# A change to a kernel

A Trainium2 kernel in raw Bass. Each change is traced through the code before it is run; then its result is given, and at the end why.

## The inputs

From the reference program:

~~~python
kernel_name = 'mk_cond_resid_d2_seqx_r4_64bf8c'
~~~

The reference program's inputs, by name, type and shape:

~~~text
x: float32 [16, 256, 512]
cond_2048: float32 [16, 512]
L0_cond_W_emb: float32 [512, 1024]
L0_cond_b_emb: float32 [1024]
L0_cond_g_norm: float32 [512]
L0_cond_W_qkv: float32 [512, 1536]
L0_cond_g_q: float32 [32]
L0_cond_g_k: float32 [32]
L0_cond_W_out: float32 [512, 512]
L1_cond_W_ih: float32 [512, 1536]
L1_cond_W_hh: float32 [512, 1536]
L1_cond_b_ih: float32 [1536]
L1_cond_b_hh: float32 [1536]
~~~

## The kernel

This version passes the check below. Parts that the changes do not touch are left out, as marked.

~~~python
from contextlib import ExitStack
import concourse.bass as bass
from concourse import mybir
F32 = mybir.dt.float32
F32R = mybir.dt.float32r
BF16 = mybir.dt.bfloat16
ALU = mybir.AluOpType
ACT = mybir.ActivationFunctionType
AXX = mybir.AxisListType.X
NB = 16
T = 256
D = 512
NH = 16
DH = 32
KC = 4
ST = 8
NT = T // ST
NU = NB * 8
EPS = 1e-6
ADDR = 16512
SPACE = 212832
PASS = [("rows", 1, 0), ("rows", 1, 1)]
for _b in range(NB):
# ... lines 24 to 28 left out
    if _n < NB:
        PASS += [("turn", _n, 0, 1), ("project", _n, 0, 0), ("turn", _n, 1, 1), ("project", _n, 1, 0), ("turn", _n, 0, 0),
                 ("project", _n, 0, 2), ("turn", _n, 1, 0), ("project", _n, 1, 2)]
    if _m < NB:
        PASS += [("rows", _m, 0), ("rows", _m, 1)]
    PASS += [("out", _b, 0)]
BANK = {p: (7, 3)[k % 2] for k, p in enumerate(PASS)}
# ... lines 36 to 55 stand in the diff
        base = [ADDR]
        def sb(name, shape, dt=F32):
            n = 2 if dt == BF16 else 4
            for k in shape[1:]:
                n *= k
            h = nc.alloc_sbuf_tensor_at(name, shape, dt, offset=base[0])
            base[0] += (n + 31) // 32 * 32
            assert base[0] <= ADDR + SPACE, name
            return h[:]
        ident = sb("ident", [128, 128])
# ... lines 66 to 81 left out
        bias = sb("bias", [128, 3 * D])
        a_w = base[0]
        wqh = sb("wqh", [128, KC, 3 * D], F32R)
        wql = sb("wql", [128, KC, 3 * D], F32R)
        a_st = base[0]
        st = [(sb(f"kst{e}", [128, 4, 2, KC, 128], F32R), sb(f"qst{e}", [128, 4, 2, KC, 128], F32R)) for e in range(2)]
        a_kh = base[0]
        kh, kl, qh, ql = (sb(n, [128, 2, KC, 128], F32R) for n in ("kh", "kl", "qh", "ql"))
        a_xf = base[0]
        xf = sb("xf", [128, 2, T])
        a_xh = base[0]
        xh = sb("xh", [128, KC, T], F32R)
        xl = sb("xl", [128, KC, T], F32R)
        a_xb = base[0]
        xb = sb("xb", [128, 2, D])
        raw = sb("raw", [128, 2, D])
        a_wo = base[0]
        wo_h = sb("wo_h", [128, KC, D], F32R)
        a_wl = base[0]
        wo_l = sb("wo_l", [128, KC, D], F32R)
        oh = sb("oh", [128, KC, T], F32R)
        ol = sb("ol", [128, KC, T], F32R)
        xres = sb("xres", [128, D])
        x1s = sb("x1s", [128, D])
        V = sb("V", [128, 2, 2, D])
        a_sq = base[0]
        sq = sb("sq", [128, 2, D])
        a_P = base[0]
        P = sb("P", [128, 2, 4, T])
        PT = sb("PT", [128, 4, 2, 128])
        base[0] = a_st
# ... lines 113 to 118 left out
        E = sb("E", [128, NB])
        assert base[0] <= a_kh
        base[0] = a_P
        bhh = sb("bhh", [128, 3 * D])
        base[0] = a_wl
        wout = sb("wout", [128, KC, D])
        base[0] = a_w
        whh = sb("whh", [128, KC, 3 * D])
        wih_h = sb("wih_h", [128, KC, 3 * D], F32R)
        assert base[0] <= a_st
        wst = sb("wst", [128, KC, 3 * D])
        base[0] = a_st
        wih_l = sb("wih_l", [128, KC, 3 * D], F32R)
        x1h, x1l = (sb(n, [128, 2, KC, 128], F32R) for n in ("x1h", "x1l"))
# ... lines 133 to 162 stand in the diff
        base[0] = a_sq
        hG = sb("hG", [128, 2, 128])
        hT = sb("hT", [128, 128])
        x1n1 = sb("x1n1", [128, D])
        x1n = [x1n0, x1n1]
        assert base[0] <= a_P
        ps = ctx.enter_context(nc.psum_tensor("ps", [128, 8, 512], F32))
        pS = [ps[:, k, :].rearrange("p (j t) -> p j t", t=T) for k in range(3)]
        pP = ps[:, 4:6, :].rearrange("p a (j k t) -> p (a j) k t", j=2, k=2)
        pO = [ps[:, 6, 128 * e:128 * e + 128] for e in range(2)]
        pR = [ps[:, 6, 256 + 128 * e:384 + 128 * e] for e in range(2)]
        pM = ps[:, 7, :]
        F = [ps[:, 3, :], ps[:, 4, :], ps[:, 5, :]]
        pss = ps[:, 6, 0:2 * KC * NB].rearrange("p (m b) -> p m b", b=NB)
        whg = whh.rearrange("p c (g n) -> p c g n", g=3)
        def sem(name):
            return ctx.enter_context(nc.semaphore(name))
        s_x, s_xr, s_lc, s_lwe, s_lwo, s_bl = (sem(n) for n in ("x", "xres", "consts", "wemb", "wout", "biases"))
        s_lw = {g: sem(f"wqkv{g}") for g in range(3)}
        s_id, s_cT, s_cTs, s_cp, s_cd, s_ca, s_ss, s_aff, s_ws, s_wsd, s_woh, s_wi, s_bias = (
            sem(n) for n in ("ident", "cond_turned", "cond_kept", "cond_proj", "cond_low", "cond_high", "ss", "aff", "wq_high",
                             "wq_low", "wo_high", "wo_low", "bias_sum"))
        s_ssx, s_rx, s_xs, s_xT, s_xn, s_xh, s_xlo = (
            sem(n) for n in ("x_squares", "x_rsqrt", "x_scaled", "x_turned", "x_affine", "x_high", "x_low"))
        s_qkv, s_sq, s_red, s_rq, s_nrm, s_qT, s_qTs, s_kTs, s_kst, s_qst, s_v = (
            sem(n) for n in ("projected", "squared", "reduced", "rsqrt", "normed", "turned", "q_parts", "k_parts",
                             "k_stacked", "q_stacked", "v_kept"))
        s_S, s_mx, s_ex, s_ri, s_rb, s_P, s_pa, s_pd, s_rT, s_pv, s_rc, s_o, s_oh, s_ol, s_op = (
            sem(n) for n in ("scores", "maxima", "exps", "recips", "recips_wide", "p_turned", "p_low", "p_high", "recips_turned",
                             "pv", "recips_kept", "o", "o_high", "o_low", "out_proj"))
# ... lines 193 to 203 stand in the diff
            sem(n) for n in ("rz", "rn", "pre_n", "n", "parts_h", "h", "h_turned", "og"))
# ... lines 205 to 211 stand in the diff
            x_v = xscr.rearrange("(t s) b d -> t (s b) d", s=ST)
            x_j = xscr.rearrange("(t s) b (j f) -> t j b s f", s=ST, j=4)
            def load_x(b):
# ... lines 215 to 217 left out
            def stack(b, g):
                if b:
                    emptied(sp, ("turn", b, 1, g))
# ... lines 221 to 240 left out
            def x1_there(tt):
                sp.wait_ge(s_xo[tt // (NT // 2)], 16 * NB)
            def load_x1(tt):
                x1_there(tt)
                if tt >= 2:
# ... lines 246 to 280 stand in the diff
            sp.dma_start(vnat[8:12, :], g_norm.rearrange("(c p) -> c p", p=128)).then_inc(s_lc, 16)
            for j in range(4):
                sp.dma_start(vnat[12:13, 32 * j:32 * j + 32], g_q.rearrange("(o p) -> o p", o=1)).then_inc(s_lc, 16)
# ... lines 284 to 289 left out
            sp.dma_start(bias, b_ih.rearrange("(o n) -> o n", o=1).to_broadcast([128, 3 * D])).then_inc(s_bl, 16)
            sp.dma_start(bhh, b_hh.rearrange("(o n) -> o n", o=1).to_broadcast([128, 3 * D])).then_inc(s_bl, 16)
# ... lines 292 to 294 left out
            for b in range(NB):
# ... lines 296 to 306 left out
                if n < NB:
                    stack(n, 1)
                    stack(n, 0)
# ... lines 310 to 319 stand in the diff
                    load_x1(1)
                    load_gx(0)
                    load_x1(2)
# ... lines 323 to 325 left out
                if m == NB:
                    sp.wait_ge(s_kst, 256 * NB)
                    sp.wait_ge(s_qst, 256 * NB)
                    sp.wait_ge(s_qkv, 6 * NB)
# ... lines 330 to 336 stand in the diff
                        sp.dma_start(hG[32 * j:32 * j + 16, 1, :], cond[:, 128 * j:128 * j + 128]).then_inc(s_b0, 16)
                    for j in range(4):
                        w = W_hh[128 * j:128 * j + 128, :].rearrange("(c f) n -> f c n", c=KC)
                        sp.dma_start(whh[32 * j:32 * j + 32, :, 0:D], w[:, :, 2 * D:3 * D]).then_inc(s_lwh, 16)
                        sp.dma_start(whh[32 * j:32 * j + 32, :, D:3 * D], w[:, :, 0:2 * D]).then_inc(s_lwh, 16)
            o_v = out.rearrange("b (t s) (j f) -> t j b s f", s=ST, j=4)
            stored = 0
            for t in range(T):
                tt, s = t // ST, t % ST
# ... lines 346 to 355 stand in the diff
                            if pt < 2 or t > ST * (pt - 1) - 1:
                                load_g(pt)
                if s == ST - 1:
                    sp.wait_ge(s_og, t + 1)
                    for j in range(4):
                        sp.dma_start(o_v[tt, j], outG[32 * j:32 * j + 16, tt % 2, :, :]).then_inc(s_out[tt % 2], 16)
                    if tt + 2 <= stored:
# ... lines 363 to 369 stand in the diff
            def bank_free(piece):
                if EMPTIED[piece] > 1:
                    pe.wait_ge(s_ev[BANK[piece]], EMPTIED[piece] - 1)
# ... lines 373 to 376 left out
            def x_transpose(b, half, bank):
                v = ps[:, bank, :].rearrange("p (c t) -> p c t", c=2)
                pe.wait_ge(s_xs, 2 * b + 2)
                for k in range(2):
                    for i in range(2):
                        c = 2 * half + k
                        last = pe.transpose(v[:, k, 128 * i:128 * i + 128], xb[:, i, 128 * c:128 * c + 128], ident)
                last.then_inc(s_xT, 1)
            def project(b, i, g, bank):
                pB = ps[:, bank, :]
                m = slice(128 * i, 128 * i + 128)
                n = slice(g * D, (g + 1) * D)
# ... lines 389 to 391 left out
                for c in range(KC):
                    for k, (xp, wp) in enumerate(((xh, wqh), (xl, wqh), (xh, wql))):
                        last = pe.matmul(pB, xp[:, c, m], wp[:, c, n], start=(c == 0 and k == 0), stop=(c == KC - 1 and k == 2))
                last.then_inc(s_qkv, 1)
            def turn(b, i, g, bank):
                r = i
                v = ps[:, bank, :].rearrange("p (c t) -> p c t", c=KC)
                pe.wait_ge(s_nrm, nth(b, i, g) + 1)
                for c in range(KC):
                    last = pe.transpose(v[:, c, :], raw[:, r, 128 * c:128 * c + 128], ident)
                last.then_inc(s_qT, 1)
            def scores(U, h):
                b, c, i = U // 8, U % 4, U % 8 // 4
                H = 2 * U + h
# ... lines 406 to 415 left out
                for j in range(2):
                    last = pe.matmul(pS[H % 3][:, j, :], qst[:, 2 * h + j, i, c, :], kst[:, 2 * h + j, :, c, :],
                                     start=True, stop=True)
                last.then_inc(s_S, 1)
            def turn_p(U):
                for j in range(4):
# ... lines 422 to 425 left out
                    for k in range(2):
                        last = pe.transpose(pP[:, j, k, :], P[:, U % 2, j, 128 * k:128 * k + 128], ident)
                    if j % 2:
                        last.then_inc(s_P, 1)
            def times_v(U):
                b, c = U // 8, U % 4
                e2 = U % 2
# ... lines 433 to 442 left out
                for k in range(2):
                    for j in range(4):
                        h = 4 * c + j
                        last = pe.matmul(pO[e2][32 * j:32 * j + 32, :], V[:, b % 2, k, 32 * h:32 * h + 32], PT[:, j, k, :],
                                         start=(k == 0), stop=(k == 1))
                last.then_inc(s_pv, 1)
# ... lines 449 to 451 left out
                pe.transpose(pR[e2], rB, ident).then_inc(s_rT, 1)
            def out_proj(b, i):
                bank = BANK["out", b, i]
                m = slice(128 * i, 128 * i + 128)
# ... lines 456 to 458 left out
                for c in range(KC):
                    for k, (op, wp) in enumerate(((oh, wo_h), (ol, wo_h), (oh, wo_l))):
                        last = pe.matmul(ps[:, bank, :], op[:, c, m], wp[:, c, :], start=(c == 0 and k == 0),
                                         stop=(c == KC - 1 and k == 2))
                last.then_inc(s_op, 1)
            def turn_x1(tt, bank):
                v = bank.rearrange("p (c t) -> p c t", c=KC)
                pe.wait_ge(s_xl[tt % 2], 16 * (tt // 2 + 1))
                if tt:
                    pe.wait_ge(s_1c, 2 * tt)
                for c in range(KC):
                    last = pe.transpose(v[:, c, :], x1n[tt % 2][:, 128 * c:128 * c + 128], ident)
                last.then_inc(s_1T, 1)
            pe.wait_ge(s_lc, 176)
            pe.wait_ge(s_id, 2)
            for c in range(KC):
                pe.transpose(pM[:, NB * c:NB * c + NB], cnat[:, 128 * c:128 * c + 128], ident[0:NB, 0:NB])
            pe.transpose(pM[:, 128:142], vnat, ident[0:14, 0:14]).then_inc(s_cT, 1)
            pe.wait_ge(s_cTs, 2)
            pe.wait_ge(s_lwe, 16)
            for h in range(2):
                for c in range(KC):
                    last = pe.matmul(ps[32 * c:32 * c + 32, 4 + h, :], condT[:, c, :], wemb[:, c, D * h:D * h + D],
                                     start=True, stop=True)
                last.then_inc(s_cp, 1)
            pe.wait_ge(s_cTs, 4)
            for m in range(2 * KC):
                if m % KC == 0:
                    pe.wait_ge((s_cd, s_ca)[m // KC], 1)
                last = pe.matmul(pss[:, m, :], V[:, 1, m // KC, 128 * (m % KC):128 * (m % KC) + 128], E, start=True, stop=True)
            last.then_inc(s_ss, 1)
# ... lines 490 to 495 left out
            turn(0, 0, 1, 0)
            turn(0, 1, 1, 1)
            for i in range(2):
# ... lines 499 to 501 left out
                turn(0, i, 0, i)
# ... lines 503 to 505 left out
            def passed(piece):
                kind, *a = piece
                bank_free(piece)
                if kind == "project":
                    project(*a, BANK[piece])
                elif kind == "turn":
                    turn(*a, BANK[piece])
                elif kind == "rows":
# ... lines 514 to 516 left out
            def first_gate(g):
                bank = (7, 3, 7)[g]
                if g == 0:
                    emptied(pe, ("out", NB - 1, 0))
                    pe.wait_ge(s_1c, 2)
                    pe.wait_ge(s_wsl, 3 * KC)
                elif g == 2:
                    pe.wait_ge(s_gb, 1)
                for c in range(KC):
                    for m, (xp, wp) in enumerate(((x1h, wih_h), (x1l, wih_h), (x1h, wih_l))):
                        last = pe.matmul(ps[:, bank, :], xp[:, 0, c, :], wp[:, c, g * D:(g + 1) * D],
                                         start=(c == 0 and m == 0), stop=(c == KC - 1 and m == 2))
                last.then_inc(s_g, 1)
            scores(0, 0)
            scores(0, 1)
            for U in range(NU):
# ... lines 533 to 536 left out
                if n < NB:
                    if u == 0:
                        passed(("project", n, 0, 1))
                    elif u == 2:
                        passed(("turn", n, 0, 1))
# ... lines 542 to 561 left out
                if n < NB:
                    if u == 0:
                        passed(("project", n, 1, 1))
                    elif u == 2:
                        passed(("turn", n, 1, 1))
                    elif u == 3:
                        passed(("turn", n, 0, 0))
                    elif u == 4:
                        passed(("turn", n, 1, 0))
# ... lines 571 to 575 left out
                if n == NB:
                    if u == 4:
                        passed(("out", b, 0))
                    elif u == 5:
                        emptied(pe, ("out", b - 1, 1))
                        turn_x1(0, ps[:, 3, :])
# ... lines 582 to 598 stand in the diff
                pe.wait_ge(s_pa, NU)
# ... lines 600 to 624 stand in the diff
                        last = pe.matmul(ps[32 * j:32 * j + 32, q, 0:192], hT[:, 32 * c:32 * c + 32],
                                         whg[:, c, :, 128 * j + 64 * q:128 * j + 64 * q + 64],
                                         start=False, stop=(c == KC - 1), skip_group_check=True)
                    if c == KC - 1:
                        last.then_inc(s_sum[q], 1)
# ... lines 630 to 641 stand in the diff
                v.wait_ge(s_rx, 2 * b + 2)
                for i in range(2):
                    v.tensor_scalar(xb[:, i, :], xb[:, i, :], rx[:, i:i + 1], None, ALU.mult).then_inc(s_xs, 1)
            def affine(b, half, bank):
                r = ps[:, bank, :].rearrange("p (c t) -> p c t", c=2)
# ... lines 647 to 651 left out
                for k in range(2):
                    c = 2 * half + k
                    done = v.tensor_scalar(xf[:, k, :], r[:, k, :], Aff[:, c, b:b + 1], Shf[:, c, b:b + 1], ALU.mult, ALU.add)
                done.then_inc(*((s_ev[bank], 1) if b else (s_xn, 1)))
            def squares(b, i, g):
# ... lines 657 to 660 left out
                v.tensor_reduce(ssq[:, i, :], sq[:, i, :].rearrange("p (h d) -> p h d", d=DH), AXX, ALU.add).then_inc(s_red, 1)
            def normalize(b, i, g):
                k = nth(b, i, g)
                rv = raw[:, i, :].rearrange("p (h d) -> p h d", d=DH)
                src = rv if b else ps[:, 2 + k, :].rearrange("p (h d) -> p h d", d=DH)
# ... lines 666 to 668 left out
                v.tensor_tensor(rv, src, rq[:, i, :].unsqueeze(2).to_broadcast([128, NH, DH]), ALU.mult).then_inc(s_nrm, 1)
            def parts(b, i, g, bank):
                r = ps[:, bank, :].rearrange("p (c t) -> p c t", c=KC)
# ... lines 672 to 674 left out
                if g == 0:
                    v.tensor_scalar(qh[:, i, :, :], r, gqs, None, ALU.mult).then_inc(s_qTs, 1)
                    v.wait_ge(s_qTs, 2 * b + i + 1)
                    low = v.scalar_tensor_tensor(out=ql[:, i, :, :], in0=r, scalar=gqs, in1=qh[:, i, :, :].bitcast(F32),
                                                 op0=ALU.mult, op1=ALU.subtract)
                else:
                    v.tensor_copy(kh[:, i, :, :], r).then_inc(s_kTs, 1)
                    v.wait_ge(s_kTs, 2 * b + i + 1)
                    low = v.tensor_tensor(kl[:, i, :, :], r, kh[:, i, :, :].bitcast(F32), ALU.subtract)
                low.then_inc(s_ev[bank] if b else s_low0[g], 1)
            def maxima(U, h):
                H = 2 * U + h
# ... lines 687 to 700 left out
            def low(U):
                c, i = U % 4, U % 8 // 4
                q = slice(128 * i, 128 * i + 128)
                v.wait_ge(s_oh, U + 1)
                v.tensor_tensor(ol[:, c, q], rTs[:, U % 2, :], oh[:, c, q].bitcast(F32), ALU.subtract).then_inc(s_ol, 1)
            def out_sum(b, i):
# ... lines 707 to 713 left out
                v.tensor_tensor(x1s, ps[:, BANK["out", b, i], :], xres, ALU.add).then_inc(s_ev[BANK["out", b, i]], 1)
            def wih_low(g, c):
                n = slice(g * D, (g + 1) * D)
                v.wait_ge(s_wsp, KC * g + c + 1)
                v.tensor_tensor(wih_l[:, c, n], wst[:, c, n], wih_h[:, c, n].bitcast(F32), ALU.subtract).then_inc(s_wsl, 1)
            def x1_low(tt, bank):
                r = bank.rearrange("p (c t) -> p c t", c=KC)
                v.wait_ge(s_1c, 2 * tt + 1)
                v.tensor_tensor(x1l[:, tt % 2, :, :], r, x1h[:, tt % 2, :, :].bitcast(F32), ALU.subtract).then_inc(s_1c, 1)
            def keep_gate(tt, g, bank):
                e2 = tt % 2
# ... lines 725 to 736 stand in the diff
            v.wait_ge(s_id, 3)
            v.tensor_copy(condT[:, :, 0:NB], pM[:, 0:KC * NB].rearrange("p (c b) -> p c b", c=KC)).then_inc(s_cTs, 1)
            v.tensor_tensor(E2, ident[:, 0:64].rearrange("p (a b) -> p a b", b=32)[:, :, 0:NB],
                            ident[:, 64:128].rearrange("p (a b) -> p a b", b=32)[:, :, 0:NB], ALU.add).then_inc(s_cTs, 1)
            v.wait_ge(s_cTs, 3)
            v.tensor_tensor(E, E2[:, 0, :], E2[:, 1, :], ALU.add).then_inc(s_cTs, 1)
            v.wait_ge(s_cp, 1)
            v.tensor_copy(V[:, 1, 0, :], ps[:, 4, :]).then_inc(s_cd, 1)
            v.wait_ge(s_ss, 1)
            v.wait_ge(s_cTs, 1)
            v.tensor_tensor(Aff, pss[:, 0:KC, :], vT[:, 0:KC].unsqueeze(2).to_broadcast([128, KC, NB]), ALU.add).then_inc(s_aff, 1)
            v.tensor_tensor(Shf, pss[:, KC:2 * KC, :], vT[:, KC:2 * KC].unsqueeze(2).to_broadcast([128, KC, NB]),
                            ALU.add).then_inc(s_aff, 1)
# ... lines 750 to 753 left out
            v.scalar_tensor_tensor(out=Aff, in0=Aff, scalar=1.0, in1=vT[:, 8:12].unsqueeze(2).to_broadcast([128, KC, NB]),
                                   op0=ALU.add, op1=ALU.mult).then_inc(s_aff, 1)
            for k, g in enumerate((1, 0, 2)):
                n = slice(g * D, (g + 1) * D)
                v.wait_ge(s_ws, k + 1)
                v.tensor_tensor(wql[:, :, n], wstage[:, :, n], wqh[:, :, n].bitcast(F32), ALU.subtract).then_inc(s_wsd, 1)
# ... lines 760 to 775 left out
            for c in range(KC):
                v.tensor_tensor(wout[:, c, 128 * c:128 * c + 128], wout[:, c, 128 * c:128 * c + 128], ident, ALU.add).then_inc(s_wi, 1)
            v.wait_ge(s_woh, 1)
            v.tensor_tensor(wo_l, wout, wo_h.bitcast(F32), ALU.subtract).then_inc(s_wi, 1)
            v.wait_ge(s_bl, 32)
            v.tensor_tensor(bias[:, 0:2 * D], bias[:, 0:2 * D], bhh[:, 0:2 * D], ALU.add).then_inc(s_bias, 1)
            maxima(0, 0)
            maxima(0, 1)
            for U in range(NU):
# ... lines 785 to 789 left out
                if n == NB and 0 <= k < 3 * KC:
                    wih_low(k // KC, k % KC)
                if u == 1 and b:
                    out_sum(b - 1, 1)
                if n < NB:
                    if u == 1:
                        normalize(n, 0, 1)
                    elif u == 2:
                        normalize(n, 1, 1)
                        parts(n, 0, 1, BANK["turn", n, 0, 1])
# ... lines 800 to 803 left out
                    elif u == 5 and m < NB:
                        x_scale(m)
                    elif u == 6:
# ... lines 807 to 818 stand in the diff
                    maxima(U + 1, 1)
                if n == NB and 0 <= k + 1 < 3 * KC:
                    wih_low((k + 1) // KC, (k + 1) % KC)
                if n < NB:
                    if u == 0:
                        squares(n, 0, 1)
                    elif u == 2:
                        squares(n, 0, 0)
                        parts(n, 1, 1, BANK["turn", n, 1, 1])
                    elif u == 3:
                        squares(n, 1, 0)
                        parts(n, 0, 0, BANK["turn", n, 0, 0])
                    elif u == 4:
                        parts(n, 1, 0, BANK["turn", n, 1, 0])
                elif u == 2:
                    v.wait_ge(s_b0, 64)
                    v.transpose(hT, hG[:, 1, :]).then_inc(s_hc, 1)
                elif u == 6:
                    keep_gate(0, 0, ps[:, 7, :])
# ... lines 838 to 846 left out
                v.tensor_copy(rB.rearrange("p (j d) -> p j d", j=4),
                              rinv[:, U % 2, :].unsqueeze(2).to_broadcast([128, 4, DH])).then_inc(s_rb, 1)
# ... lines 849 to 854 left out
                if n == NB and 0 <= k + 2 < 3 * KC:
                    wih_low((k + 2) // KC, (k + 2) % KC)
# ... lines 857 to 862 left out
                elif n == NB and u == 5:
                    x1_low(0, ps[:, 3, :])
                elif n == NB and u == 6:
                    keep_gate(0, 1, ps[:, 3, :])
            scale(NU - 1)
# ... lines 868 to 874 stand in the diff
                    v.wait_ge(s_tr, 2 * t + q + 1)
                    v.scalar_tensor_tensor(out=v_v[:, q, :], in0=v_rz[:, q, 0:64], scalar=1.0, in1=ps[:, q, 0:64],
                                           op0=ALU.add, op1=ALU.mult).then_inc(s_u, 1)
                def one_less_z(q):
                    v.tensor_scalar(v_c[:, q, :], v_rz[:, q, 64:128], -0.5, 0.5, ALU.mult, ALU.add)
                def before_n(q):
                    v.wait_ge(s_u, 2 * t + q + 1)
                    v.scalar_tensor_tensor(out=v_w[:, q, :], in0=v_v[:, q, :], scalar=0.5, in1=gi[:, f[q]],
                                           op0=ALU.mult, op1=ALU.add).then_inc(s_w, 1)
                def z_times_h(q):
                    v.scalar_tensor_tensor(out=v_h[:, q, :], in0=v_rz[:, q, 64:128], scalar=1.0, in1=h_old[:, f[q]],
                                           op0=ALU.add, op1=ALU.mult)
                def new_part(q):
                    v.wait_ge(s_n, 2 * t + q + 1)
                    v.tensor_tensor(v_n[:, q, :], v_n[:, q, :], v_c[:, q, :], ALU.mult).then_inc(s_d, 1)
                def new_h(q):
                    v.wait_ge(s_d, 2 * t + q + 1)
                    v.scalar_tensor_tensor(out=h_new[:, f[q]], in0=v_h[:, q, :], scalar=0.5, in1=v_n[:, q, :],
                                           op0=ALU.mult, op1=ALU.add).then_inc(s_h, 1)
                def turn_h(q):
                    if t < T - 1:
                        v.wait_ge(s_h, 2 * t + q + 1)
                        v.transpose(hT[:, f[q]], h_new[:, f[q]]).then_inc(s_hc, 1)
                r_times_n(0)
                if t >= 2:
                    v.wait_ge(s_og, t - 1)
# ... lines 901 to 923 stand in the diff
            def square(b):
                s.wait_ge(s_x, 16 * (b + 1))
                if b:
# ... lines 927 to 933 left out
            def x_high(b, half):
                h = slice(2 * half, 2 * half + 2)
# ... lines 936 to 940 left out
                s.copy(xh[:, h, :], xf).then_inc(s_xh, 1)
            def keep_raw(b, i, g):
                k = nth(b, i, g)
                bank = BANK["project", b, i, g]
                s.wait_ge(s_qkv, 6 * b + k - 4 * b + 1)
                s.wait_ge(s_qT, k - 1)
                s.copy(raw[:, i, :], ps[:, bank, :]).then_inc(s_ev[bank], 1)
# ... lines 948 to 950 left out
            def keep_v(b, i):
                bank = BANK["project", b, i, 2] if b else 2 + i
# ... lines 953 to 955 left out
                s.copy(V[:, b % 2, i, :], ps[:, bank, :]).then_inc(s_ev[bank] if b else s_v, 1)
            def exps(U, h):
                H = 2 * U + h
# ... lines 959 to 965 left out
                for j in (2 * h, 2 * h + 1):
                    last = s.activation(P[:, U % 2, j, :], pS[H % 3][:, j % 2, :], ACT.Exp, bias=nmx[:, U % 2, j:j + 1],
                                        accum_out=rsum[:, U % 2, j:j + 1])
                last.then_inc(s_ex, 1)
            def keep_recips(U):
# ... lines 971 to 973 left out
                s.copy(rTs[:, U % 2, :], pR[U % 2]).then_inc(s_rc, 1)
            def wih_high(g, c):
                n = slice(g * D, (g + 1) * D)
                s.wait_ge(s_lwi[g], 16)
                s.copy(wih_h[:, c, n], wst[:, c, n]).then_inc(s_wsp, 1)
            def x1_high(tt, bank):
                s.wait_ge(s_1T, tt + 1)
                if tt == 0:
                    s.wait_ge(s_lwi[2], 16)
# ... lines 983 to 992 stand in the diff
            for k, g in enumerate((1, 0, 2)):
                n = slice(g * D, (g + 1) * D)
                s.wait_ge(s_lw[g], 16)
                s.copy(wqh[:, :, n], wstage[:, :, n]).then_inc(s_ws, 1)
# ... lines 997 to 1000 left out
            for k in range(4):
# ... lines 1002 to 1004 left out
                s.activation(sq[:, k % 2, :], ps[:, 2 + k, :], ACT.Square).then_inc(s_sq, 1)
# ... lines 1006 to 1010 left out
            s.copy(wo_h, wout).then_inc(s_woh, 1)
            exps(0, 0)
            exps(0, 1)
            for U in range(NU):
# ... lines 1015 to 1017 left out
                if n == NB and 0 <= k < 3 * KC:
                    wih_high(k // KC, k % KC)
# ... lines 1020 to 1033 left out
                    keep_recips(U - 1)
                if U + 1 < NU:
                    exps(U + 1, 0)
                if n == NB and 0 <= k + 1 < 3 * KC:
# ... lines 1038 to 1045 stand in the diff
                s.copy(PT[:, 0:2, :, :], pP[:, 0:2, :, :]).then_inc(s_pa, 1)
                if U + 1 < NU:
                    exps(U + 1, 1)
                if n == NB and 0 <= k + 2 < 3 * KC:
                    wih_high((k + 2) // KC, (k + 2) % KC)
                if m < NB and u == 2:
                    square(m)
                elif m < NB and u == 5:
# ... lines 1054 to 1076 stand in the diff
                g_.wait_ge(s_ssx, 2 * b + 2)
                g_.tensor_scalar(msx, ssx, 1.0 / D, EPS, ALU.mult, ALU.add).then_inc(s_rx, 1)
                g_.wait_ge(s_rx, 2 * b + 1)
                if b:
                    g_.wait_ge(s_xs, 2 * b)
                else:
                    g_.wait_ge(s_id, 4)
                g_.tensor_tensor(rx, msx, mh[:, 0:2], ALU.pow).then_inc(s_rx, 1)
            def x_low(b, half):
                h = slice(2 * half, 2 * half + 2)
                g_.wait_ge(s_xh, 2 * b + half + 1)
                g_.tensor_tensor(xl[:, h, :], xf, xh[:, h, :].bitcast(F32), ALU.subtract).then_inc(s_xlo, 1)
            def rsqrt(b, i, g):
                k = nth(b, i, g)
                g_.wait_ge(s_red, k + 1)
                g_.tensor_scalar(msq[:, i, :], ssq[:, i, :], 1.0 / DH, EPS, ALU.mult, ALU.add).then_inc(s_rq, 1)
                g_.wait_ge(s_rq, 2 * k + 1)
                if k >= 2:
                    g_.wait_ge(s_nrm, k - 1)
# ... lines 1096 to 1109 stand in the diff
                             channel_multiplier=1).then_inc(s_id, 1)
            g_.memset(condT, 0.0).then_inc(s_id, 1)
            g_.memset(mh, -0.5).then_inc(s_id, 1)
            rsqrt_x(0)
# ... lines 1114 to 1122 left out
            for b in range(NB):
# ... lines 1124 to 1134 left out
                if m == NB:
                    g_.wait_ge(s_kst, 256 * NB)
                    g_.wait_ge(s_qst, 256 * NB)
                    g_.wait_ge(s_qkv, 6 * NB)
# ... lines 1139 to 1165 stand in the diff
                        g_.wait_ge(s_S, 2 * NU)
                    clear(1, 2 * t, 2)
_INS = ['x', 'cond_2048', 'L0_cond_W_emb', 'L0_cond_b_emb', 'L0_cond_g_norm', 'L0_cond_W_qkv', 'L0_cond_g_q',
        'L0_cond_g_k', 'L0_cond_W_out', 'L1_cond_W_ih', 'L1_cond_W_hh', 'L1_cond_b_ih', 'L1_cond_b_hh']
_OUTS = [((16, 256, 512), 'float32')]
def kernel(**inputs):
# ... lines 1172 to 1177 left out
    for name in _INS:
        a = _np.ascontiguousarray(inputs[name])
        arrays[f"in_{name}_dram"] = a
        args.append(nc.dram_tensor(f"in_{name}_dram", a.shape, _mybir.dt.from_np(a.dtype), kind="ExternalInput").ap())
    for i, (shape, dtype) in enumerate(_OUTS):
        dt = _mybir.dt.from_np(_np.dtype(dtype))
        args.append(nc.dram_tensor(f"out_{i}_dram", shape, dt, kind="ExternalOutput").ap())
# ... lines 1185 to 1188 left out
~~~

## The check

Each version is built for the chip and then run in the instruction-level simulator with its race detector on. The run must end, and the outputs must be finite and agree with the reference within bounds. A version can fail by a data race, a semaphore race, a deadlock, NaN or inf, wrong values, a read of memory that it has not written, or a refusal by the build. The simulator fills memory that was never written with NaN and refuses most reads of bytes that still belong to an earlier tile.

## Change 1, to the kernel above

~~~diff
--- before.py
+++ after.py
@@ -36,20 +36,21 @@
 EMPTIED = {p: k // 2 + 1 for k, p in enumerate(PASS)}
 BANK["out", NB - 1, 1] = 7
 EMPTIED["out", NB - 1, 1] = EMPTIED["out", NB - 1, 0] + 1
-PIECES = 24 * (NT - 1)
+GP = 3 * KC
+PIECES = 3 * GP * (NT - 1)
 START = [0, 0]
 for _t in range(1, T):
     _d = START[-1]
-    START.append(min(_d + (5 if _d < 24 else 4 if _d < 3 * _t + 12 else 3), PIECES))
+    START.append(min(_d + (7 if _d < 3 * GP else 6 if 2 * _d < 9 * _t + 72 else 4 + _t % 2), PIECES))
 assert START[-1] == PIECES
 def pieces(t):
     for k in range(START[t], START[t + 1]):
-        tt, p = 1 + k // 24, k % 24
-        yield tt, p // 8, p // 4 % 2, p % 4, p == 20 and tt + 1 < NT
+        tt, p = 1 + k // (3 * GP), k % (3 * GP)
+        yield tt, p // GP, p % GP, p == 30 and tt + 1 < NT
 def nth(b, i, g):
     return 4 * b + 2 * (1 - g) + i
 def cond_resid_kernel(nc, x, cond, W_emb, b_emb, g_norm, W_qkv, g_q, g_k, W_out, W_ih, W_hh, b_ih, b_hh, out):
-    gscr = nc.dram_tensor("gscr", [NT, 128, 4, 5, 128], F32, kind="Internal").ap()
+    gscr = nc.dram_tensor("gscr", [NT, 128, 4, 3, 128], F32, kind="Internal").ap()
     xscr = nc.dram_tensor("xscr", [T, NB, D], F32, kind="Internal").ap()
     with ExitStack() as ctx:
         arena = ctx.enter_context(nc.sbuf_tensor("arena", [128, SPACE // 4], F32))
@@ -133,30 +134,19 @@
         a_st1 = a_st + 2 * 16384
         assert base[0] <= a_st1
         base[0] = a_st1
-        GI1 = sb("GI1", [128, ST, 5, 128], F32R)
+        GI1 = sb("GI1", [128, ST, 5, 128])
         outG = sb("outG", [128, 2, ST, 128])
         assert base[0] <= a_kh
         base[0] = a_kh
-        GI0 = sb("GI0", [128, ST, 5, 128], F32R)
-        a_nat = [base[0], a_wo]
-        nat0 = sb("nat0", [128, 5, D])
+        GI0 = sb("GI0", [128, ST, 5, 128])
+        nat0 = sb("nat0", [128, 3, D])
         x1n0 = sb("x1n0", [128, D])
-        pair = sb("pair", [128, 128], F32R)
-        BN = sb("BN", [128, 128], F32R)
+        BN = sb("BN", [128, 128])
         assert base[0] <= a_wo
         base[0] = a_wo
-        nat1 = sb("nat1", [128, 5, D])
+        nat1 = sb("nat1", [128, 3, D])
         assert base[0] <= a_wo + 16384
         nat = [nat0, nat1]
-        base[0] = a_nat[0]
-        natr0 = sb("natr0", [128, 4, D], F32R)
-        base[0] = a_nat[1]
-        natr1 = sb("natr1", [128, 4, D], F32R)
-        natr = [natr0, natr1]
-        base[0] = a_nat[0]
-        bnf = sb("bnf", [128, 128])
-        pairf = sb("pairf", [128, 128])
-        bnl = sb("bnl", [128, 128], F32R)
         GI = [GI0, GI1]
         base[0] = a_P
         v_rz, v_v, v_w, v_n, v_c, v_h = (sb(f"v{k}", [128, 2, 128 if k == 0 else 64]) for k in range(6))
@@ -193,11 +183,11 @@
         s_ev = {3: sem("bank3_empty"), 7: sem("bank7_empty")}
         s_low0 = [sem("q_low0"), sem("k_low0")]
         s_xo = [sem("x1_out0"), sem("x1_out1")]
-        s_bz, s_bb, s_b0, s_bn, s_bnl, s_lwh, s_wsp, s_wsl = (
-            sem(n) for n in ("pool_setup", "bn_load", "h0_load", "bn_parts", "bn_low", "whh", "wih_high", "wih_low"))
+        s_bz, s_bb, s_b0, s_lwh, s_wsp, s_wsl = (
+            sem(n) for n in ("pool_setup", "bn_load", "h0_load", "whh", "wih_high", "wih_low"))
         s_lwi = [sem(f"wih{g}") for g in range(3)]
-        s_1T, s_1c, s_g, s_gb, s_gh, s_gx = (
-            sem(n) for n in ("x1_turned", "x1_parts", "gate", "gate_kept", "gate_high", "gate_low"))
+        s_1T, s_1c, s_g, s_gb, s_sd = (
+            sem(n) for n in ("x1_turned", "x1_parts", "gate", "gate_kept", "seeded"))
         s_xl, s_st, s_gl, s_out = ([sem(f"{n}{e}") for e in range(2)] for n in ("x1_load", "gate_out", "gate_in", "h_out"))
         s_sum = [sem("sum0"), sem("sum1")]
         s_tr, s_u, s_w, s_n, s_d, s_h, s_hc, s_og = (
@@ -205,7 +195,7 @@
         def emptied(eng, piece):
             eng.wait_ge(s_ev[BANK[piece]], EMPTIED[piece])
         def loaded(eng, tt):
-            eng.wait_ge(s_gl[tt % 2], 192 * (tt // 2 + 1))
+            eng.wait_ge(s_gl[tt % 2], 128 * (tt // 2 + 1))
         block = ctx.enter_context(nc.Block())
         @block.sync
         def _(sp):
@@ -246,35 +236,25 @@
                     sp.wait_ge(s_1T, tt - 1)
                 sp.dma_start(x1n[tt % 2], x_v[tt]).then_inc(s_xl[tt % 2], 16)
             def load_gx(tt):
-                g = GI[tt % 2].bitcast(F32)
                 x1_there(tt)
-                sp.wait_ge(s_bz, (11, 19)[tt % 2])
+                sp.wait_ge(s_bz, (9, 17)[tt % 2])
                 if tt >= 2:
                     sp.wait_ge(s_og, ST * (tt - 1))
                     sp.wait_ge(s_h, 2 * ST * (tt - 1))
                 for j in range(4):
-                    sp.dma_start(g[32 * j:32 * j + 16, :, 4, :], x_j[tt, j]).then_inc(s_gl[tt % 2], 16)
+                    sp.dma_start(GI[tt % 2][32 * j:32 * j + 16, :, 4, :], x_j[tt, j]).then_inc(s_gl[tt % 2], 16)
             def load_g(tt):
                 v = gscr[tt].rearrange("(s b) j g f -> j b s (g f)", s=ST)
-                g = GI[tt % 2].bitcast(F32)
                 if tt:
                     load_gx(tt)
-                sp.wait_ge(s_st[tt % 2], 80 * (tt // 2 + 1))
+                sp.wait_ge(s_st[tt % 2], 48 * (tt // 2 + 1))
                 for j in range(4):
-                    sp.dma_start(g[32 * j:32 * j + 16, :, 1:4, :].rearrange("p s g f -> p s (g f)"),
-                                 v[j, :, :, 0:384]).then_inc(s_gl[tt % 2], 16)
-                    sp.dma_start(g[32 * j + 16:32 * j + 32, :, 1:3, :].rearrange("p s g f -> p s (g f)"),
-                                 v[j, :, :, 384:640]).then_inc(s_gl[tt % 2], 16)
+                    sp.dma_start(GI[tt % 2][32 * j:32 * j + 16, :, 1:4, :].rearrange("p s g f -> p s (g f)"),
+                                 v[j]).then_inc(s_gl[tt % 2], 16)
             def store_gate(tt, g):
                 e2 = tt % 2
-                if g == 2:
-                    sp.wait_ge(s_gb, 3 * tt + 3)
-                    sp.dma_start(gscr[tt, :, :, 2, :], nat[e2][:, 4, :].rearrange("p (j f) -> p j f", j=4)).then_inc(s_st[e2], 16)
-                    return
-                sp.wait_ge(s_gx, 2 * tt + g + 1)
-                for m, k in ((g, g), (2 + g, 3 + g)):
-                    sp.dma_start(gscr[tt, :, :, k, :],
-                                 natr[e2].bitcast(F32)[:, m, :].rearrange("p (j f) -> p j f", j=4)).then_inc(s_st[e2], 16)
+                sp.wait_ge(s_gb, 3 * tt + g + 1)
+                sp.dma_start(gscr[tt, :, :, g, :], nat[e2][:, g, :].rearrange("p (j f) -> p j f", j=4)).then_inc(s_st[e2], 16)
             load_x(0)
             sp.dma_start(cnat, cond).then_inc(s_lc, 16)
             sp.dma_start(vnat[0:8, :], b_emb.rearrange("(c p) -> c p", p=128)).then_inc(s_lc, 16)
@@ -310,10 +290,6 @@
                     store_x1(b, 0)
                     load_residual(b, 1)
                 else:
-                    sp.wait_ge(s_bn, 2)
-                    for j in range(4):
-                        q = slice(32 * j + 16, 32 * j + 32)
-                        sp.dma_start(BN[q].bitcast(F32), bnl[q].bitcast(F32)).then_inc(s_bnl, 16)
                     store_x1(b, 0)
                     load_residual(b, 1)
                     load_x1(0)
@@ -330,7 +306,7 @@
                     sp.wait_ge(s_qT, 4 * NB)
                     sp.wait_ge(s_red, 4 * NB)
                     for j in range(4):
-                        sp.dma_start(bnf[32 * j:32 * j + 32, :], b_hh[2 * D + 128 * j:2 * D + 128 * j + 128]
+                        sp.dma_start(BN[32 * j:32 * j + 32, :], b_hh[2 * D + 128 * j:2 * D + 128 * j + 128]
                                      .rearrange("(o n) -> o n", o=1).to_broadcast([32, 128])).then_inc(s_bb, 16)
                     sp.wait_ge(s_bz, 1)
                     for j in range(4):
@@ -346,10 +322,10 @@
                 if t == 0:
                     load_x1(3)
                     store_x1(NB - 1, 1)
-                for pt, g, h, c, turn in pieces(t):
+                for pt, g, k, turn in pieces(t):
                     if turn and pt + 3 < NT:
                         load_x1(pt + 3)
-                    if (h, c) == (1, KC - 1):
+                    if k == GP - 1:
                         store_gate(pt, g)
                         if g == 2:
                             stored = pt
@@ -363,7 +339,7 @@
                         load_g(tt + 2)
             for e in range(2):
                 sp.wait_ge(s_out[e], 64 * (NT // 2))
-                sp.wait_ge(s_st[e], 80 * (NT // 2))
+                sp.wait_ge(s_st[e], 48 * (NT // 2))
                 sp.wait_ge(s_xo[e], 16 * NB)
         @block.tensor
         def _(pe):
@@ -582,17 +558,11 @@
                     elif u == 6:
                         first_gate(1)
             times_v(NU - 1)
-            def inject(t):
-                gi = GI[t // ST % 2][:, t % ST, :, :]
-                if t % ST == 0:
-                    loaded(pe, t // ST)
+            def first_seed():
+                loaded(pe, 0)
+                phase_a_done()
                 for q in range(2):
-                    if t == 0:
-                        phase_a_done()
-                        pe.wait_ge(s_bz, 3)
-                    else:
-                        pe.wait_ge(s_u, 2 * t + q - 1)
-                    pe.matmul(ps[:, q, 0:192], pair, gi[:, 0:3, 64 * q:64 * q + 64], start=True, stop=False,
+                    pe.matmul(ps[:, q, 0:192], ident, GI0[:, 0, 0:3, 64 * q:64 * q + 64], start=True, stop=False,
                               skip_group_check=True)
             def phase_a_done():
                 pe.wait_ge(s_ex, 2 * NU)
@@ -600,25 +570,29 @@
                 pe.wait_ge(s_pd, NU)
                 pe.wait_ge(s_ol, NU)
                 pe.wait_ge(s_gb, 3)
-            def gate_piece(tt, g, h, c):
+            def gate_piece(tt, g, k):
                 G = 3 * (tt - 1) + g
-                n = slice(256 * h, 256 * h + 256)
-                if c == 0 and h == 0:
+                c = k // 3
+                xp, wp = ((x1h, wih_h), (x1l, wih_h), (x1h, wih_l))[k % 3]
+                if k == 0:
                     pe.wait_ge(s_1c, 2 * tt + 2)
                     if G >= 2:
                         pe.wait_ge(s_gb, G + 2)
-                for m, (xp, wp) in enumerate(((x1h, wih_h), (x1l, wih_h), (x1h, wih_l))):
-                    last = pe.matmul(F[G % 2][:, n], xp[:, tt % 2, c, :], wp[:, c, g * D + 256 * h:g * D + 256 * h + 256],
-                                     start=(c == 0 and m == 0), stop=(c == KC - 1 and m == 2))
-                if (h, c) == (1, KC - 1):
+                last = pe.matmul(F[G % 2], xp[:, tt % 2, c, :], wp[:, c, g * D:(g + 1) * D], start=(k == 0), stop=(k == GP - 1),
+                                 skip_group_check=True)
+                if k == GP - 1:
                     last.then_inc(s_g, 1)
-            inject(0)
+            first_seed()
             for t in range(T):
                 for q, c in ((0, 0), (0, 1), (1, 0), (0, 2), (0, 3), (1, 1), (1, 2), (1, 3)):
                     if (q, c) == (0, 0):
+                        if t:
+                            pe.wait_ge(s_sd, 2 * t - 1)
+                        else:
+                            pe.wait_ge(s_lwh, 128)
                         pe.wait_ge(s_hc, 2 * t if t else 1)
-                        if t == 0:
-                            pe.wait_ge(s_lwh, 128)
+                    elif (q, c) == (1, 0) and t:
+                        pe.wait_ge(s_sd, 2 * t)
                     elif (q, c) == (0, 2) and t:
                         pe.wait_ge(s_hc, 2 * t + 1)
                     for j in range(4):
@@ -630,12 +604,10 @@
                 if t == 0:
                     turn_x1(1, F[2])
                     passed(("out", NB - 1, 1))
-                for pt, g, h, c, turned in pieces(t):
+                for pt, g, k, turned in pieces(t):
                     if turned:
                         turn_x1(pt + 1, F[2])
-                    gate_piece(pt, g, h, c)
-                if t < T - 1:
-                    inject(t + 1)
+                    gate_piece(pt, g, k)
         @block.vector
         def _(v):
             def x_scale(b):
@@ -725,12 +697,11 @@
                 v.wait_ge(s_g, 3 * tt + g + 1)
                 if tt == 0 and g == 0:
                     v.wait_ge(s_bias, 1)
-                    v.wait_ge(s_bnl, 64)
                 elif tt == 1 and g == 0:
                     v.wait_ge(s_op, 2 * NB)
                 elif tt >= 2 and g == 0:
-                    v.wait_ge(s_st[e2], 80 * (tt // 2))
-                v.tensor_tensor(nat[e2][:, 4 if g == 2 else 2 + g, :], bank, bias[:, g * D:(g + 1) * D], ALU.add).then_inc(s_gb, 1)
+                    v.wait_ge(s_st[e2], 48 * (tt // 2))
+                v.tensor_tensor(nat[e2][:, g, :], bank, bias[:, g * D:(g + 1) * D], ALU.add).then_inc(s_gb, 1)
             x_scale(0)
             v.wait_ge(s_cT, 1)
             v.tensor_copy(vT, pM[:, 128:142]).then_inc(s_cTs, 1)
@@ -807,12 +778,6 @@
                         if m < NB:
                             affine(m, 1, BANK["rows", m, 1])
                         out_sum(b, 0)
-                elif u == 2:
-                    v.wait_ge(s_bb, 64)
-                    v.tensor_copy(BN, bnf).then_inc(s_bn, 1)
-                    v.wait_ge(s_bn, 1)
-                    v.wait_ge(s_bz, 3)
-                    v.tensor_tensor(bnl, bnf, BN.bitcast(F32), ALU.subtract).then_inc(s_bn, 1)
                 elif u == 7:
                     keep_gate(0, 2, ps[:, 7, :])
                 if U + 1 < NU:
@@ -868,7 +833,7 @@
             high(NU - 1)
             low(NU - 1)
             for t in range(T):
-                gi = GI[t // ST % 2].bitcast(F32)[:, t % ST, 3, :]
+                gi = GI[t // ST % 2][:, t % ST, 3, :]
                 h_old, h_new = hG[:, (t + 1) % 2, :], hG[:, t % 2, :]
                 f = [slice(0, 64), slice(64, 128)]
                 def r_times_n(q):
@@ -901,23 +866,23 @@
                 one_less_z(0)
                 before_n(0)
                 z_times_h(0)
+                new_part(0)
+                new_h(0)
                 r_times_n(1)
+                turn_h(0)
+                before_n(1)
                 one_less_z(1)
-                new_part(0)
-                before_n(1)
-                new_h(0)
                 z_times_h(1)
-                turn_h(0)
                 new_part(1)
                 new_h(1)
                 turn_h(1)
                 if t == 0:
                     x1_low(1, F[2])
                     out_sum(NB - 1, 1)
-                for pt, g, h, c, turned in pieces(t):
+                for pt, g, k, turned in pieces(t):
                     if turned:
                         x1_low(pt + 1, F[2])
-                    if (h, c) == (1, KC - 1):
+                    if k == GP - 1:
                         keep_gate(pt, g, F[(3 * (pt - 1) + g) % 2])
         @block.scalar
         def _(s):
@@ -983,10 +948,6 @@
                 if tt >= 2:
                     s.wait_ge(s_g, 3 * (tt - 1))
                 s.copy(x1h[:, tt % 2, :, :], bank.rearrange("p (c t) -> p c t", c=KC)).then_inc(s_1c, 1)
-            def gate_high(tt, g):
-                e2 = tt % 2
-                s.wait_ge(s_gb, 3 * tt + g + 1)
-                s.copy(natr[e2][:, g, :], nat[e2][:, 2 + g, :]).then_inc(s_gh, 1)
             square(0)
             s.wait_ge(s_cp, 2)
             s.copy(V[:, 1, 1, :], ps[:, 5, :]).then_inc(s_ca, 1)
@@ -1038,8 +999,6 @@
                     wih_high((k + 1) // KC, (k + 1) % KC)
                 if n < NB and u == 0:
                     keep_raw(n, 1, 1)
-                elif n == NB and u == 6:
-                    gate_high(0, 0)
                 s.wait_ge(s_P, 2 * U + 1)
                 if U:
                     s.wait_ge(s_pv, U)
@@ -1054,23 +1013,33 @@
                     x_high(m, 0)
                 elif n == NB and u == 5:
                     x1_high(0, ps[:, 3, :])
-                elif n == NB and u == 6:
-                    gate_high(0, 1)
             keep_recips(NU - 1)
             for t in range(T):
-                for q in range(2):
+                def gates(q):
                     s.wait_ge(s_sum[q], t + 1)
                     s.activation(v_rz[:, q, :], ps[:, q, 64:192], ACT.Tanh, scale=0.5).then_inc(s_tr, 1)
-                for q in range(2):
+                def tanh_n(q):
                     s.wait_ge(s_w, 2 * t + q + 1)
                     s.activation(v_n[:, q, :], v_w[:, q, :], ACT.Tanh).then_inc(s_n, 1)
+                def seed(q):
+                    if t == T - 1:
+                        return
+                    if q == 0 and (t + 1) % ST == 0:
+                        loaded(s, (t + 1) // ST)
+                    s.wait_ge(s_u, 2 * t + q + 1)
+                    s.copy(ps[:, q, 0:192].rearrange("p (g f) -> p g f", g=3),
+                           GI[(t + 1) // ST % 2][:, (t + 1) % ST, 0:3, 64 * q:64 * q + 64]).then_inc(s_sd, 1)
+                gates(0)
+                tanh_n(0)
+                gates(1)
+                seed(0)
+                tanh_n(1)
+                seed(1)
                 if t == 0:
                     x1_high(1, F[2])
-                for pt, g, h, c, turned in pieces(t):
+                for pt, g, k, turned in pieces(t):
                     if turned:
                         x1_high(pt + 1, F[2])
-                    if (h, c) == (1, KC - 1) and g < 2:
-                        gate_high(pt, g)
         @block.gpsimd
         def _(g_):
             def rsqrt_x(b):
@@ -1096,14 +1065,8 @@
                 g_.tensor_tensor(rq[:, i, :], msq[:, i, :], mh, ALU.pow).then_inc(s_rq, 1)
             def clear(e2, k, n):
                 g = GI[e2][:, k:k + n]
-                g_.memset(g[:, :, 1:5, :].bitcast(F32), 0.0).then_inc(s_bz, 1)
-                g_.wait_ge(s_bz, 3 + 8 * e2 + k + 1)
-                g_.tensor_copy(g[:, :, 0, :], BN.bitcast(F32).unsqueeze(1).to_broadcast([128, n, 128])).then_inc(s_bz, 1)
-            def gate_low(tt, g):
-                e2 = tt % 2
-                k = 2 + g
-                g_.wait_ge(s_gh, 2 * tt + g + 1)
-                g_.tensor_tensor(natr[e2][:, k, :], nat[e2][:, k, :], natr[e2][:, g, :].bitcast(F32), ALU.subtract).then_inc(s_gx, 1)
+                g_.memset(g[:, :, 1:5, :], 0.0).then_inc(s_bz, 1)
+                g_.tensor_copy(g[:, :, 0, :], BN.unsqueeze(1).to_broadcast([128, n, 128])).then_inc(s_bz, 1)
             g_.memset(ident, 0.0).then_inc(s_id, 1)
             g_.wait_ge(s_id, 1)
             g_.affine_select(out=ident, in_=ident, compare_op=ALU.not_equal, fill=1.0, base=0, pattern=[[-1, 128]],
@@ -1139,27 +1102,18 @@
                     g_.wait_ge(s_qT, 4 * NB)
                     g_.wait_ge(s_red, 4 * NB)
                     g_.memset(hG, 0.0).then_inc(s_bz, 1)
-                    g_.affine_select(out=pairf, in_=ident, compare_op=ALU.not_equal, fill=1.0, base=-16, pattern=[[-1, 128]],
-                                     channel_multiplier=1).then_inc(s_bz, 1)
-                    g_.wait_ge(s_bz, 2)
-                    g_.tensor_copy(pair, pairf).then_inc(s_bz, 1)
                 if n == NB:
-                    g_.wait_ge(s_bnl, 64)
+                    g_.wait_ge(s_bb, 64)
                     for k in range(4):
                         clear(0, 2 * k, 2)
-                    gate_low(0, 0)
-                    gate_low(0, 1)
             for t in range(T):
                 tt, k = t // ST, t % ST
-                for pt, g, h, c, turned in pieces(t):
-                    if (h, c) == (1, KC - 1) and g < 2:
-                        gate_low(pt, g)
                 g_.wait_ge(s_h, 2 * t + 2)
                 if k == 0:
                     loaded(g_, tt)
                     if tt >= 2:
                         g_.wait_ge(s_out[tt % 2], 64 * (tt // 2))
-                g_.tensor_tensor(outG[:, tt % 2, k, :], hG[:, t % 2, :], GI[tt % 2].bitcast(F32)[:, k, 4, :],
+                g_.tensor_tensor(outG[:, tt % 2, k, :], hG[:, t % 2, :], GI[tt % 2][:, k, 4, :],
                                  ALU.add).then_inc(s_og, 1)
                 if t < 4:
                     if t == 0:
~~~

### Trace

1. Inventory, in diff order.
- Schedule: `PIECES = 3 * GP * (NT - 1)`, START and `pieces` change; `gscr` has 3 gates.
- SBUF: GI0/GI1 and BN become F32, nat0/nat1 shrink, and pair, natr, bnf and bnl go.
- Semaphores: s_bn, s_bnl, s_gh and s_gx go; s_sd comes; the `loaded` count is 128.
- SP: load_gx, load_g, store_gate, the BN load and the s_st totals.
- PE: `first_seed` (banks 0 and 1), one-matmul gate pieces (banks 3 and 4), s_sd waits.
- DVE: keep_gate index and waits, bnl work removed, recurrence order changed.
- ScalarE: gate_high removed, `gates`/`tanh_n`/`seed` added.
- GpSimd: pairf, gate_low and the wait inside `clear` removed.

2. START. GP=12 and PIECES=36*31=1116. Steps 1 to 6 add 7, so START[7]=42. Sixes follow up to START[24]=144, then START[25]=148, START[26]=154, and from there START is 4.5t+37 at even t. START[240] would be 1117, so it is capped at 1116 and the assert holds. Tile tt must be complete before the ScalarE seed of step 8tt-1: START[7]=42>=36, START[15]=90>=72, and later about 36tt+32. No starvation.

3. SP loads. Tile 1 finishes in t=6 and `pt < 2` loads it at once. Tile 4 ends exactly at START[24]=144, so `stored`=4 in t=23; 23>23 is false, and the s==7 branch loads it. Each tile is loaded once. s_gl gets 64 from load_gx and 64 from load_g, which is 128. s_st gets 3*16=48 per tile. Both agree.

4. GI clear. s_bz is 1 from hG plus 8 per buffer, giving 9 and 17, as load_gx waits. Does removing the wait between memset and copy matter? The memset covers slots 1:5 and the copy writes slot 0, so they are disjoint. BN is ready through `g_.wait_ge(s_bb, 64)`.

5. Moved bytes, relative to a_kh: GI0 0-20480, nat0 to 26624, x1n0 to 28672, BN to 29184, all below a_wo at 34816. BN and x1n0 now lie in xb (26624-30720). The BN load follows `s_qkv >= 6*NB`; those projections depend on the turned rows, so xb readers are finished. nat0 lies over xh/xl, and keep_gate(0,0) waits s_g, behind all projections on PE. nat1 (6144 bytes) fits in wo_h, released by `s_op >= 2*NB`.

6. Does the seed accumulate? The Trainium skill's PSUM page says VectorE and ScalarE writes leave the written bits alone, and a matmul without first_mm adds where they are set. `first_seed` sets the bits for columns 0:192 of banks 0 and 1 on all 128 partitions with start=True. Later starts go to banks 3, 4, 5 and 7, so the bits stay set. Its operands are both F32. The ScalarE copy writes 4-byte elements. Slots BN, r, z match the n, r, z order of whh.

7. Seed ordering. At step t seeds raise s_sd to 2t+1 and 2t+2; PE at step t waits 2t-1 for q=0 and 2t for q=1. The seed waits `s_u >= 2t+q+1`, after r_times_n read 0:64, which itself waited s_tr for the tanh read of 64:192. GI reuse: load_gx(tt) waits `s_h >= 16(tt-1)`; that h came through matmuls that waited s_sd for the last seed from the old tile. Ordered.

8. Gate pieces. k==0 waits `s_gb >= G+2`, which is keep of G-2 done. Banks 3 and 4 alternate; bank 5 holds turned x1. For G=0 and 1, phase_a_done covers the previous readers. `k == GP - 1` raises s_g once per gate. keep_gate's s_st threshold 48*(tt//2) matches the earlier tiles of its parity.

9. hT overwrite. Can `turn_h(0)` write hT[:,0:64] while PE still reads it for q=1? It follows `r_times_n(1)`, which waits s_tr 2t+2, hence s_sum[1] at t+1, and q=1's last matmul ends PE's recurrence reads of the step. Closed. s_n, s_w and s_d counts also keep order q=0, q=1 with no cycle.

10. DVE recurrence, q=0: `one_less_z(0)`, `before_n(0)`, `z_times_h(0)`, `new_part(0)`. new_part reads v_c[:,0], written without an increment. It waits s_n 2t+1, which needs tanh_n(0), which needs s_w 2t+1 from before_n(0), issued after one_less_z(0) on the in-order engine. Covered. v_h[:,0] is covered by s_d of new_part(0), behind z_times_h(0).

11. q=1: `before_n(1)`, `one_less_z(1)`, `z_times_h(1)`, `new_part(1)`. Does the same chain cover v_c[:,1]? new_part(1) waits s_n 2t+2, raised by tanh_n(1) after s_w 2t+2, raised by before_n(1). That now stands ahead of one_less_z(1). At t=0, s_w=2 and s_n=2 can both be reached before the write of v_c[:,1] is complete. `v.tensor_scalar(v_c[:, q, :], ...)` has no then_inc, and z_times_h(1) neither waits nor increments. The old order put one_less_z(1) before before_n(1), so it had the edge. v_h[:,1] still has its edge through s_d.

12. Is DVE queue order enough for this read after write? The Trainium skill's Vector engine page says the DRAIN does not make a same-engine read-after-write safe; it also measured that one intervening DVE op removes the stale read, and z_times_h(1) is such an op. So values may come out right, but no semaphore orders the pair. The kernel itself waits on its own semaphores at other such pairs: s_u in before_n, s_d in new_h, s_h in turn_h. The race detector has nothing to order the write and read of v_c[:,1].

13. Weighing. Space, counts, seeding and slot reuse close. The open pair is v_c[:,1], written by one_less_z(1) and read by new_part(1), present in every step from t=0 on any schedule. The forecast is a reported data race in the first recurrence step; the remaining doubt is whether the detector accepts the intervening instruction as ordering.

Verdict before the run: it fails with a data race (chance of passing: 12 in 100).

### Result

The version failed with a data race.

~~~text
RaceCondition: Single-core race (core 0)
READ(v4_118) without proper synchronization with prior op WRITE(v4_118) which is DVE instruction #1453, but this READ is only synchronized with DVE instructions through #1452.
Prior Instruction I-22682 : DVE TensorScalarPtr out=[dt.float32@v4_118_set+64:[[128, 128], [1, 64]]] in=[dt.float32@v0_114_set+192:[[256, 128], [1, 64]], -0.5, 0.5] op0=AluOpType.mult reverse0=False op1=AluOpType.add reverse1=False apply_transpose=False is_tensor_scalar_addr=False is_scalar_tensor_tensor=False is_tensor_tensor_scan=False negate_second_output=False 
Current Instruction I-22685 : DVE TensorTensor wait:S[n]>=2 out=[dt.float32@v3_117_set+64:[[128, 128], [1, 64]]] in=[dt.float32@v3_117_set+64:[[128, 128], [1, 64]], dt.float32@v4_118_set+64:[[128, 128], [1, 64]]] op=AluOpType.mult  update:S[parts_h]++1
~~~

## Trying a fix

Step 11 found it. The WRITE, I-22682 (DVE #1453), is `one_less_z(1)` into `v4` at +64; the READ, I-22685, is `new_part(1)`, whose `S[n]>=2` proves completion only through #1452, `before_n(1)`. `one_less_z(1)` must again precede the instruction that raises `s_w`.

~~~diff
--- before.py
+++ after.py
@@ -871,6 +871,6 @@
                 r_times_n(1)
                 turn_h(0)
+                one_less_z(1)
                 before_n(1)
-                one_less_z(1)
                 z_times_h(1)
                 new_part(1)
~~~

With the swap, `s_w` at 2t+2 follows the `v_c[:, 1]` write, and `tanh_n(1)` carries that order through `s_n` to `new_part(1)`. `one_less_z(1)` still follows the `s_tr` wait in `r_times_n(1)`. No count, buffer or wait changes, so no cycle appears. `v_h[:, 1]` keeps its `s_d` edge. The doubt is a later fault hidden by this early stop, in seeding, tile reuse or the new gate schedule; the trace found none. Chance of passing: 87 in 100.

The patched version passed the check.

The pass confirms that the `v_c[:, 1]` pair is ordered under this check; the patched version was not run on a chip. The patch cures the fault with one moved line. It keeps the seeds, the gate pieces and the rest of the reordering, and gives up only starting `before_n(1)` before `one_less_z(1)`. An increment on `one_less_z(1)` with a wait in `new_part(1)` would be another place to mend.

## Why change 1 failed

The deciding rule comes from the race detector: a same-engine read on the Vector engine needs synchronization with the prior write, and queue order does not supply it. The earlier kernel met it because `one_less_z(1)` stood ahead of the `s_w` increment in `before_n(1)`. The Trainium skill's Vector engine page measured that one intervening DVE op removed the stale read, and `z_times_h(1)` stands between, so harm on a chip is unclear, and not run.

The trace in hindsight. The forecast was right. Step 11 decided it, and step 10 rightly clears q=0, where `one_less_z(0)` precedes `before_n(0)`. Recounting gives the same figures: START[7]=42, START[24]=144, START[26]=154, cap at START[240], s_gl 128, s_st 48, s_bz 9 and 17, BN at 28672 to 29184. The patched version's pass supports steps 2 to 9 under this check, since it differs by one moved line. Step 13's doubt is settled: the detector does not take `z_times_h(1)` as ordering. The stale read in step 12 stays open for a chip.

To carry over. When same-engine Vector instructions are reordered, list each write whose reader does not wait for that write's own increment, and check that it still precedes an instruction whose increment the reader waits for, directly or through another engine, separately for each half.
